# A change to a kernel

A Trainium2 kernel in Tile for eight cores. Each change is traced through the code before it is run; then its result is given, and at the end why.

## The inputs

From the reference program:

~~~python
kernel_name = 'mk_adj_ffn_d1_adj_r2_de0d4d'
~~~

The reference program's inputs, by name, type and shape, before any split over the cores:

~~~text
x: bfloat16 [4096, 128]
adj: bfloat16 [4096, 4096]
L0_gnn_neigh_W: bfloat16 [128, 128]
L0_gnn_lin_W: bfloat16 [128, 256]
L0_ffn_ln1_w: bfloat16 [128]
L0_ffn_ln2_w: bfloat16 [128]
L0_ffn_wq: bfloat16 [128, 128]
L0_ffn_wk: bfloat16 [64, 128]
L0_ffn_wv: bfloat16 [64, 128]
L0_ffn_wo: bfloat16 [128, 128]
L0_ffn_router_w: bfloat16 [8, 128]
L0_ffn_w1: bfloat16 [8, 341, 128]
L0_ffn_w2: bfloat16 [8, 128, 341]
L0_ffn_w3: bfloat16 [8, 341, 128]
~~~

## The kernel

This version passes the check below. Parts that the changes do not touch are left out, as marked.

~~~python
import numpy as np
from contextlib import ExitStack
import concourse.bass as bass
import concourse.tile as tile
from concourse import mybir
from concourse.masks import make_identity
BF = mybir.dt.bfloat16
F32 = mybir.dt.float32
FR = mybir.dt.float32r
I32 = mybir.dt.int32
ACTF = mybir.ActivationFunctionType
OP = mybir.AluOpType
AX = mybir.AxisListType
N = 4096
C = 128
NT = 512
HD = 32
NE = 8
HID = 341
GROUPS = [list(range(8))]
SUB = [(0, 114), (114, 114), (228, 113)]
def input_shard_spec():
    return {}
def _tables():
# ... lines 25 to 29 left out
    for r in range(8):
        cs[r, :, 0, :] = np.tile(cos[r::8].T, (4, 1))
        cs[r, :, 1, :] = np.tile(sin[r::8].T, (4, 1))
# ... lines 33 to 40 left out
def kernel(tc, ins, outs):
# ... lines 42 to 48 left out
    def rsqrt(pool, v, n, tag):
        y = pool.tile([128, n], F32, tag=tag + "y", name=tag + "y")
        nc.gpsimd.tensor_tensor(y[:], v, mhalf[0][:, 0:n], op=OP.pow)
        return y
    mhalf = []
    with ExitStack() as es:
        cp = es.enter_context(tc.sbuf_pool(name="const", bufs=1))
        wk_ = es.enter_context(tc.sbuf_pool(name="work", bufs=2))
        ident = cp.tile([128, 128], BF, name="ident")
        ident32 = cp.tile([128, 128], F32, name="ident32")
        fold = cp.tile([128, 64], BF, name="fold")
        maskf = cp.tile([128, 19], F32, name="maskf")
        ln1 = cp.tile([128, 1], BF, name="ln1")
        ln2 = cp.tile([128, 1], BF, name="ln2")
        ln1f = cp.tile([128, 1], F32, name="ln1f")
        ln2f = cp.tile([128, 1], F32, name="ln2f")
        W1T = cp.tile([128, NE * HID + 1], BF, name="W1T")
        W3T = cp.tile([128, NE * HID + 1], BF, name="W3T")
        W2T = cp.tile([114, 24, C], BF, name="W2T")
        adjw = cp.tile([128, 512], BF, name="adjw")
        WoA = cp.tile([64, 4, 130], F32, name="WoA")
        RwT = cp.tile([128, 8], F32, name="RwT")
        Qst = cp.tile([97, 4, 2, 304], FR, name="Qst")
        snd = [cp.tile([128, 384], FR, name=f"snd{i}") for i in range(2)]
        x1 = cp.tile([128, 4, C], F32, name="x1")
        xnr = cp.tile([128, 4, C], F32, name="xnr")
        KG = [cp.tile([128, 8, 384], FR, name="KG")] * 2
# ... lines 76 to 78 left out
        nw = gpe.tile([128, C], BF, name="nw")
        lw = gpe.tile([128, 2 * C], BF, name="lw")
        wq = gpe.tile([128, C], BF, name="wq")
        wkv = gpe.tile([128, C], BF, name="wkv")
        wo = gpe.tile([128, C], BF, name="wo")
        rw = gpe.tile([8, C], BF, name="rw")
        xo = gpe.tile([128, 4, C], BF, name="xo")
        WqT = gpe.tile([128, 2, C], FR, name="WqT")
        WkT = gpe.tile([128, 2, C], FR, name="WkT")
        WvT = gpe.tile([128, C], FR, name="WvT")
        L1T = gpe.tile([128, C], F32, name="L1T")
        L2T = gpe.tile([128, C], F32, name="L2T")
        nwc = gpe.tile([128, C], F32, name="nwc")
        MM = gpe.tile([128, 129], F32, name="MM")
        cs = gpe.tile([128, 2, NT], F32, name="cs")
        w1n = gpe.tile([128, 22, C], BF, name="w1n")
        w3n = gpe.tile([128, 22, C], BF, name="w3n")
        w2n = gpe.tile([128, NE, HID + 1], BF, name="w2n")
        xzf = gpe.tile([128, 4, C], F32, name="xzf")
        fo = gpe.tile([128, 4, C], F32, name="fo")
        foS = gpe.tile([128, 4, C], FR, name="foS")
        foT = gpe.tile([128, 4, C], F32, name="foT")
        fA = gae.tile([128, 32, C], FR, name="fA")
        adj_t = [gae.tile([128, N], BF, name=f"adj{b}") for b in range(4)]
# ... lines 103 to 105 left out
        mhalf.append(cp.tile([128, 4], F32, name="mhalf"))
# ... lines 107 to 109 left out
        def load_adj(b):
            for hf in range(2):
                nc.sync.dma_start(
                    out=adj_t[b][:, 2048 * hf:2048 * hf + 2048],
                    in_=adjv[bass.ds(pid, 1), b, :, 2048 * hf:2048 * hf + 2048].rearrange("o p j -> (o p) j"))
# ... lines 115 to 123 left out
        gate = gpe.tile([1, 4], F32, name="gate")
        nwl = gpe.tile([128, 1], F32, name="nwl")
# ... lines 126 to 129 left out
        chk = cp.tile([128, 20], F32, name="chk")
        ones1 = cp.tile([128, 1], F32, name="ones1")
        flag = cp.tile([1, 1], I32, name="flag")
# ... lines 133 to 141 left out
        st = gpe.tile([128, 4, 6], F32, name="st")
# ... lines 143 to 145 left out
        dm = gpe.tile([128, 4], F32, name="dm")
        mean = gpe.tile([128, 4], F32, name="mean")
        var = gpe.tile([128, 4], F32, name="var")
# ... lines 149 to 155 left out
        rs = gpe.tile([128, 4], F32, name="rs")
        rh = gpe.tile([128, 4], F32, name="rh")
        rt = gpe.tile([128, 4], F32, name="rt")
        nc.vector.tensor_scalar(rh[:], var[:], -0.5, None, op0=OP.mult)
        nc.vector.tensor_scalar(rs[:].bitcast(I32), var[:].bitcast(I32), -0.5, float(0x5F3759DF), op0=OP.mult, op1=OP.add)
        for _ in range(2):
# ... lines 162 to 191 left out
        bankf = [lambda: ppe.tile([128, 512], F32, tag="mi", name="mi", bufs=3),
                 lambda: ppe.tile([128, 1024], BF, tag="tr", name="tr", bufs=3)]
        def bank():
            return bankf[0]()
        def trbank():
            return bankf[1]()
        ats = {}
        nev = [0]
        def T(P, g, i):
            if i == 0:
                ats[P, g] = gae.tile([128, 8, 2, 128], FR, tag="at", name="at", bufs=5)
# ... lines 203 to 208 left out
            src = pt[:].rearrange("p (a b) -> p a b", a=8)
            if P == 0 and nev[0] % 2 == 1:
                nc.vector.tensor_copy(at[:, :, i, :], src)
            else:
# ... lines 213 to 215 left out
        def M(P, g):
            if g == 0:
                pAs[P] = ppe.tile([128, 512], F32, tag="A", name="pA", bufs=2)
            at = ats.pop((P, g))
            for m in range(8):
                k = 8 * g + m
                nc.tensor.matmul(pAs[P][:, 0:256], lhsT=fA[:, k, :], rhs=at[:, m].rearrange("p i t -> p (i t)"),
                                 start=(k == 0), stop=(k == 31))
        def smalls1():
            p = trbank()
            nc.tensor.transpose(p[:, 0:128], lw[:, 0:128], ident[:])
            nc.tensor.transpose(p[:, 128:256], lw[:, 128:256], ident[:])
            nc.scalar.copy(L1T[:], p[:, 0:128])
            nc.scalar.copy(L2T[:], p[:, 128:256])
            pm = bank()
            nc.tensor.matmul(pm[:, 0:128], lhsT=nwc[:], rhs=L2T[:], start=True, stop=True)
            nc.scalar.copy(MM[:, 0:128], pm[:, 0:128])
        def smalls2():
# ... lines 234 to 249 left out
        def smalls3():
            p = trbank()
            nc.tensor.transpose(p[:, 0:128], wo[:], ident[:])
            nc.tensor.transpose(p[0:128, 128:136], rw[:], ident[0:8, 0:8])
            for h in range(4):
                nc.scalar.copy(WoA[0:32, h, 0:128], p[32 * h:32 * h + 32, 0:128])
            nc.scalar.copy(RwT[:], p[:, 128:136])
        def ownf1():
            p = bank()
            for b in range(4):
                nc.tensor.transpose(p[:, 128 * b:128 * b + 128], fo[:, b, :], ident32[:])
            nc.scalar.copy(foT[:].rearrange("p b c -> p (b c)"), p[:])
        def ownf2():
            pz = bank()
            for b in range(4):
                nc.tensor.matmul(pz[:, 128 * b:128 * b + 128], lhsT=foT[:, b, :], rhs=L1T[:], start=True, stop=True)
            nc.vector.tensor_tensor(xzf[:].rearrange("p b c -> p (b c)"), xo[:].rearrange("p b c -> p (b c)"), pz[:], op=OP.add)
        ATs = {}
        def evac_A(P):
            ATs[P] = wk_.tile([128, 2, 128], F32, tag="AT", name="AT")
            nc.vector.tensor_copy(ATs[P][:].rearrange("p i t -> p (i t)"), pAs.pop(P)[:, 0:256])
        xnf = {}
        def chain(P, qfirst):
            bs = (2 * P, 2 * P + 1)
            AT = ATs[P]
            pz = bank()
            pzv = pz[:].rearrange("p (i w) -> p i w", i=2)
            for i in range(2):
                nc.tensor.matmul(pzv[:, i, 0:129], lhsT=AT[:, i, :], rhs=MM[:], start=True, stop=True)
            rd = wk_.tile([128, 2], F32, tag="rd", name="rd")
            nc.vector.tensor_scalar(rd[:], pzv[:, :, 128], 1.0, None, op0=OP.add)
            nc.vector.reciprocal(rd[:], rd[:])
            s6 = wk_.tile([128, 2, 6], F32, tag="s6", name="s6")
            mv = wk_.tile([128, 2, 2], F32, tag="mv", name="mv")
            va = wk_.tile([128, 2, 2], F32, tag="va", name="va")
# ... lines 285 to 291 left out
            nc.vector.tensor_scalar(va[:, 1, :], mv[:, :, 1], 1.0 + 1e-6, 1e-11, op0=OP.mult, op1=OP.add)
            yield
            r2 = rsqrt(wk_, va[:].rearrange("p a b -> p (a b)"), 4, "rb")
            ops = []
            hb = wk_.tile([128, 2, C], F32, tag="hb", name="hb")
# ... lines 297 to 302 left out
            else:
                for f in ops:
                    f()
                    yield
            def xn():
                for i, b in enumerate(bs):
                    nc.gpsimd.tensor_scalar(xnr[:, b, :], x1[:, b, :], mv[:, i, 0:1], r2[:, i:i + 1], op0=OP.subtract, op1=OP.mult)
            xnf[P] = xn
            yield
            p = bank()
            for i in range(2):
                nc.tensor.transpose(p[:, 128 * i:128 * i + 128], hb[:, i, :], ident32[:])
            hT = wk_.tile([128, 2, 256], FR, tag="hT", name="hT")
# ... lines 316 to 318 left out
            def proj(dst, w):
                for l in range(2):
                    nc.tensor.matmul(dst, lhsT=w, rhs=hT[:, l, :], start=(l == 0), stop=(l == 1))
            yield
            tb = slice(256 * P, 256 * P + 256)
            def kpart():
# ... lines 325 to 332 left out
                t1 = wk_.tile([128, 256], F32, tag="t1", name="t1", bufs=1)
                t2 = wk_.tile([128, 256], F32, tag="t2", name="t2", bufs=1)
# ... lines 335 to 343 left out
            def qpart():
# ... lines 345 to 348 left out
                q1 = wk_.tile([128, 256], F32, tag="q1", name="q1", bufs=1)
                q2 = wk_.tile([128, 256], F32, tag="q2", name="q2", bufs=1)
                qh = wk_.tile([128, 256], FR, tag="qh", name="qh", bufs=1)
                yield
                nc.vector.tensor_tensor(q1[:], pqv[:, 0, :], cs[:, 0, tb], op=OP.mult)
                yield
                nc.vector.tensor_tensor(q2[:], pqv[:, 1, :], cs[:, 1, tb], op=OP.mult)
                yield
                nc.vector.tensor_tensor(q1[:], q1[:], q2[:], op=OP.add)
                yield
                nc.vector.tensor_copy(qh[:], q1[:])
                for h in range(4):
# ... lines 361 to 364 left out
                    else:
                        for k in range(2):
                            nc.sync.dma_start(out=Qst[32 * k:32 * k + 32, h, P, 0:256].bitcast(F32), in_=qh[hs, :].bitcast(F32))
                yield
                for h in range(4):
                    hs = slice(32 * h, 32 * h + 32)
                    nc.vector.tensor_tensor(Qst[64:96, h, P, 0:256], q1[hs, :], qh[hs, :].bitcast(F32), op=OP.subtract)
                    yield
            for f in ((qpart, kpart) if qfirst else (kpart, qpart)):
                r = f()
                if r is not None:
                    yield from r
                else:
                    yield
        wprep = []
        wcopy = [nc.scalar.copy]
        for (t, TT) in ((w1n, W1T), (w3n, W3T)):
            for g in range(3):
                def f(t=t, TT=TT, g=g):
                    nk = min(8, 22 - 8 * g)
                    pw = trbank()
                    for m in range(nk):
                        nc.tensor.transpose(pw[:, 124 * m:124 * m + 124], t[0:124, 8 * g + m, :], ident[0:124, 0:124])
                    dst = TT[:, 0:NE * HID].rearrange("c (p k) -> c k p", k=22)[:, 8 * g:8 * g + nk, :]
                    wcopy[0](dst, pw[:, 0:124 * nk].rearrange("c (k p) -> c k p", p=124))
                wprep.append(f)
        for g in range(3):
            def f(g=g):
                pw = trbank()
                for m in range(8):
                    u = 8 * g + m
                    e, j = divmod(u, 3)
                    o, n = SUB[j]
                    nc.tensor.transpose(pw[0:114, 128 * m:128 * m + 128], w2n[:, e, o:o + 114], ident[:])
                wcopy[0](W2T[:, 8 * g:8 * g + 8, :].rearrange("p a b -> p (a b)"), pw[0:114, :])
            wprep.append(f)
        def gather(i):
            with tc.collective(replica_groups=GROUPS, shared_outs=[KG[i][:]], sems=1) as cc:
                (recv,) = cc.sems
                inc = cc.remote_dma_broadcast_einops(KG[i][:], snd[i][:], remote_sem=recv,
                                                     repeat="R p f -> S p R f")
                cc.wait_inc(recv, inc, acquire=[KG[i][:]])
        man = tc.manual_schedule(engines={mybir.EngineType.PE})
        man.__enter__()
        for g in range(4):
            T(0, g, 0)
        smalls1()
        for g in range(4):
            T(0, g, 1)
        ownf1()
        smalls2()
        M(0, 0)
        M(0, 1)
        M(0, 2)
        T(1, 0, 0)
        M(0, 3)
        evac_A(0)
        ownf2()
        T(1, 1, 0)
        ch = chain(0, False)
        next(ch)
        next(ch)
        T(1, 2, 0)
        T(1, 3, 0)
        T(1, 0, 1)
        T(1, 1, 1)
        M(1, 0)
        next(ch)
        T(1, 2, 1)
        next(ch)
        M(1, 1)
        T(1, 3, 1)
        gather(0)
        next(ch)
        xnf[0]()
        smalls3()
        M(1, 2)
        M(1, 3)
        man.__exit__(None, None, None)
        man = tc.manual_schedule(engines={mybir.EngineType.PE, mybir.EngineType.DVE, mybir.EngineType.Activation,
                                          mybir.EngineType.Pool})
        man.__enter__()
        for _ in range(4):
            next(ch)
        evac_A(1)
        next(ch)
        next(ch)
        pp.__exit__(None, None, None)
        ga.__exit__(None, None, None)
        ap_ = es.enter_context(tc.sbuf_pool(name="att", bufs=1, side="right", reuse_waits="tile"))
        Vst = ap_.tile([128, 32, 2, 64], FR, name="Vst")
        KV = ap_.tile([97, 2, 32, 128], FR, name="KV")
        VR = ap_.tile([128, 16, 128], BF, name="VR")
        nc.gpsimd.memset(Vst[:, :, :, 32:64].bitcast(F32), 1.0)
        def relayout(i, c0, c1, e0, e1):
            for g in range(2):
                kvcopy(i, g, c0, c1, e0, e1)
        def kvcopy(i, g, c0, c1, e0, e1):
            src = KG[i][:, :, 0:256].rearrange("p r (c i) -> p c r i", i=16)
            kd = KV[:, g, 16 * i:16 * i + 16, :].rearrange("p c (r i) -> p c r i", i=16)
            e0(kd[0:64, c0:c1], src[64 * g:64 * g + 64, c0:c1])
            e1(kd[64:96, c0:c1], src[64 * g:64 * g + 32, c0:c1])
        def vlayout(i, eng):
            vs = KG[i][:, :, 256:384].bitcast(BF).rearrange("p r (c i) -> p c r i", i=16)
            vd = VR[:].rearrange("p c (r i) -> p c r i", i=16)
            eng(vd, vs)
        al = es.enter_context(tc.sbuf_pool(name="attL", bufs=1, reuse_waits="tile"))
        every = [[al.tile([128, 8, C], BF, name=f"every{i}{b}") for b in range(2)] for i in range(2)]
        scale = float(1.0 / np.sqrt(np.float32(HD)))
        acc = [al.tile([128, 2, C], F32, name=f"acc{i}") for i in range(2)]
        acp = [al.tile([128, 2, C], F32, name=f"acp{i}") for i in range(2)]
        flatT = [al.tile([128, 256], BF, name=f"flatT{i}") for i in range(2)]
        wgt = [al.tile([128, 2, 8], F32, name=f"wgt{i}") for i in range(2)]
        olT = [al.tile([64, 4, 256], F32, name=f"olT{i}") for i in range(2)]
        msks = [al.tile([128, 2, 8], F32, name=f"msk{i}") for i in range(2)]
        ths = [al.tile([128, 2, 8], F32, name=f"th{i}") for i in range(2)]
        lgs = [al.tile([128, 2, 8], F32, name=f"lg{i}") for i in range(2)]
        x2s = [al.tile([128, 2, C], F32, name=f"x2{i}") for i in range(2)]
        def post_z(hf, b, alloc):
            x2 = x2s[hf]
            rl = chk[:, 8 * hf:8 * hf + 8].rearrange("p (b h) -> p b h", b=2)
            zs = []
            for g in range(2):
                z = alloc[0]()
                zv = z[:].rearrange("p (i w) -> p i w", i=2)
                zs.append(zv)
                for i in range(2):
                    h = 2 * g + i
                    nc.tensor.matmul(zv[:, i, 0:129], lhsT=olT[hf][:, h, 128 * b:128 * b + 128], rhs=WoA[:, h, 0:129],
                                     start=True, stop=True)
            for g in range(2):
                nc.vector.reciprocal(rl[:, b, 2 * g:2 * g + 2], zs[g][:, :, 128])
            for h in range(4):
                nc.vector.scalar_tensor_tensor(x2[:, b, :], zs[h // 2][:, h % 2, 0:128], rl[:, b, h:h + 1],
                                               xnr[:, 2 * hf + b, :] if h == 0 else x2[:, b, :], op0=OP.mult, op1=OP.add)
            yield
        def post(hf, alloc, tanh):
            bs = slice(2 * hf, 2 * hf + 2)
            x2 = x2s[hf]
            if not tanh:
                nc.gpsimd.tensor_tensor(acc[hf][:], x1[:, bs, :], x2[:], op=OP.add)
            sq = wk_.tile([128, 2, C], F32, tag="sq", name="sq", bufs=1)
            ssq = chk[:, 16 + 2 * hf:18 + 2 * hf]
            if tanh:
                for b in range(2):
                    nc.scalar.activation(sq[:, b, :], x2[:, b, :], ACTF.Square, accum_out=ssq[:, b:b + 1])
                yield
                nc.gpsimd.tensor_scalar(ssq, ssq, 1.0 / 128, 1e-6, op0=OP.mult, op1=OP.add)
                rr = rsqrt(wk_, ssq, 2, "rc")
                nc.gpsimd.tensor_tensor(acc[hf][:], x1[:, bs, :], x2[:], op=OP.add)
                yield
            else:
                for b in range(2):
                    nc.vector.scalar_tensor_tensor(sq[:, b, :], x2[:, b, :], 1.0, x2[:, b, :], op0=OP.mult, op1=OP.mult,
                                                   accum_out=ssq[:, b:b + 1])
                nc.vector.tensor_scalar(ssq, ssq, 1.0 / 128, 1e-6, op0=OP.mult, op1=OP.add)
                rr = rsqrt(wk_, ssq, 2, "rc")
            fl = wk_.tile([128, 2, C], F32, tag="fl", name="fl", bufs=1)
            for b in range(2):
                nc.vector.tensor_scalar(fl[:, b, :], x2[:, b, :], rr[:, b:b + 1], None, op0=OP.mult)
            done = checks.pop()() if checks and tanh else None
            for _ in range(1 if tanh else 4):
                yield
            pf = alloc[0]()
            for b in range(2):
                nc.tensor.transpose(pf[:, 128 * b:128 * b + 128], fl[:, b, :], ident32[:])
            fT = wk_.tile([128, 256], F32, tag="fT", name="fT", bufs=1)
            nc.vector.tensor_scalar(fT[:], pf[:, 0:256], ln2f[:, 0:1], None, op0=OP.mult)
            (nc.gpsimd if tanh else nc.vector).tensor_copy(flatT[hf][:], fT[:])
            if done:
                done()
            yield
            pl = alloc[0]()
            plv = pl[:, 0:16].rearrange("p (b e) -> p b e", b=2)
            for b in range(2):
                nc.tensor.matmul(plv[:, b, :], lhsT=fT[:, 128 * b:128 * b + 128], rhs=RwT[:], start=True, stop=True)
            mx = wk_.tile([128, 2], F32, tag="mx", name="mx")
            lg = lgs[hf]
            t8 = wk_.tile([128, 2, 8], F32, tag="t8", name="t8")
            bc = lambda t: t.unsqueeze(2).to_broadcast([128, 2, 8])
            nc.vector.tensor_reduce(mx[:], plv, axis=AX.X, op=OP.max)
            if tanh:
                yield
            nc.vector.tensor_tensor(lg[:], plv, bc(mx[:]), op=OP.subtract)
            th = ths[hf]
            nc.scalar.activation(th[:], lg[:], ACTF.Tanh if tanh else ACTF.Exp, scale=0.5 if tanh else 1.0)
            yield "logits"
            msk = msks[hf]
            nu = wk_.tile([128, 2, 8], F32, tag="nu", name="nu")
            zs = wk_.tile([128, 2], F32, tag="zs", name="zs")
            den = wk_.tile([128, 2], F32, tag="den", name="den")
            t8s = [lambda b=b: nc.vector.max(t8[:, b, :], lg[:, b, :]) for b in range(2)]
            mks = [lambda: nc.vector.tensor_tensor(msk[:], lg[:], t8[:, :, 1:2].to_broadcast([128, 2, 8]), op=OP.is_ge)]
            to_exp = [
                lambda: nc.vector.tensor_scalar(nu[:], th[:], -1.0, 1.0, op0=OP.mult, op1=OP.add),
                lambda: nc.vector.reciprocal(nu[:], nu[:]),
                lambda: nc.vector.scalar_tensor_tensor(th[:], th[:], 1.0, nu[:], op0=OP.add, op1=OP.mult),
            ]
            ops = [f for p in zip(to_exp, t8s + mks) for f in p] if tanh else t8s + mks
            ops += [
                lambda: nc.vector.tensor_reduce(zs[:], th[:], axis=AX.X, op=OP.add),
                lambda: nc.vector.tensor_tensor(th[:], th[:], msk[:], op=OP.mult),
                lambda: nc.vector.tensor_reduce(den[:], th[:], axis=AX.X, op=OP.add),
                lambda: nc.vector.scalar_tensor_tensor(den[:], zs[:], 1e-9, den[:], op0=OP.mult, op1=OP.add),
                lambda: nc.vector.reciprocal(den[:], den[:]),
                lambda: nc.vector.tensor_tensor(wgt[hf][:], th[:], bc(den[:]), op=OP.mult),
            ]
            for f in ops:
                f()
                if tanh:
                    yield
            yield
        posts = []
        checks = []
        alloc = [None]
        def step_posts():
            if posts:
                if next(posts[0], 1) == 1:
                    posts.pop(0)
        with tc.psum_pool(name="psS", bufs=2, reuse_waits="tile") as pp:
            O = [[None, None], [None, None]]
            Ov = [[None, None], [None, None]]
            def open_O(q):
                for g in range(2):
                    O[g][q] = pp.tile([128, 512], F32, tag=f"O{g}{q}", name=f"O{g}{q}", bufs=1)
                    Ov[g][q] = O[g][q][0:64, :].rearrange("p (h t) -> p h t", h=2)
            def mbank(tags):
                n_ = [0]
                def f(dt=F32):
                    n_[0] ^= 1
                    return pp.tile([128, 512 if dt == F32 else 1024], dt, tag=tags[n_[0]], name="xb", bufs=1)
                return f
            early, late = mbank(("O01", "O11")), mbank(("O00", "O10"))
            alloc[0] = late
            bankf[:] = [early, lambda: early(BF)]
            def keep_warm(n):
                S = pp.tile([128, 2, 512], F32, tag="S", name="Sw")
                for k in range(n):
                    nc.tensor.matmul(S[:, k % 2, :], lhsT=ident[:], rhs=adjw[:], start=True, stop=True)
            def vprep(i, eng):
                for hf in range(2):
                    pv = late()
                    pv8 = pv[:].rearrange("p (c w) -> p c w", c=8)
                    for c in range(8):
                        nc.tensor.matmul(pv8[:, c, :], lhsT=VR[:, 8 * hf + c, :], rhs=fold[:], start=True, stop=True)
                    c0 = 16 * i + 8 * hf
                    eng(Vst[:, c0:c0 + 8, :, 0:32], pv8.rearrange("p c (g d) -> p c g d", g=2))
            def diag(hf):
                b = 16 * hf
                cm = [(b + c, 2) for c in range(0, 8, 2)] + [(b + c, 4) for c in range(8, 16, 4)]
                return [(hf, c, m, g) for (c, m) in cm for g in range(2)]
# ... lines 616 to 620 left out
            def span(hf, c):
                lo = max(0, c - 16 * hf) * 16
                return lo, 256 - lo
            def emit_S(it):
                hf, c0, m, g = it
                S = pp.tile([128, 2, 512], F32, tag="S", name="S")
                Sv = S[:].rearrange("p a w -> p (a w)").rearrange("p (d h w) -> p d h w", d=m, h=2)
                for d in range(m):
                    lo, _ = span(hf, c0 + d)
                    n = span(hf, c0)[1]
                    nc.tensor.matmul(Sv[:, d, :, 0:n], lhsT=KV[0:96, g, c0 + d, :], rhs=Qst[0:96, 2 * g:2 * g + 2, hf, lo:lo + n],
                                     start=True, stop=True)
                return Sv
            def emit_exp(it, Sv):
                hf, c0, m, g = it
                n = span(hf, c0)[1]
                P = al.tile([128, 1024], FR, tag="P", name="P", bufs=4)
# ... lines 638 to 646 left out
            def mask_P(Pv, m):
                Pd = Pv[:, :, :, 0:16].rearrange("p d h w -> p (d h) w")
                nc.vector.scalar_tensor_tensor(Pd, Pd.bitcast(F32), 1e30, maskf[:, 0:16].unsqueeze(1).to_broadcast([128, 2 * m, 16]),
                                               op0=OP.min, op1=OP.mult)
            def emit_PV(it, Pv):
                hf, c0, m, g = it
                for d in range(m):
                    c = c0 + d
                    lo, n = span(hf, c)
                    nc.tensor.matmul(Ov[g][hf][:, :, lo:256], lhsT=Vst[:, c, g, :], rhs=Pv[:, d, :, 0:n],
                                     start=(c == 0), stop=(c == 16 * hf + 15), skip_group_check=True)
            def evac_ol(q, j0, j1, act=False):
                for g in range(2):
                    (nc.scalar.copy if act and g else nc.vector.tensor_copy)(olT[q][:, 2 * g:2 * g + 2, j0:j1], Ov[g][q][:, :, j0:j1])
            cv, ca, cg = nc.vector.tensor_copy, nc.scalar.copy, nc.gpsimd.tensor_copy
            bankf[:] = [late, lambda: late(BF)]
            bankf[:] = [early, lambda: early(BF)]
            ch1 = chain(1, True)
            next(ch1)
            bankf[:] = [late, lambda: late(BF)]
            wprep.pop(0)()
            wprep.pop(0)()
            keep_warm(5)
            next(ch)
            kvcopy(0, 0, 0, 4, ca, ca)
            kvcopy(0, 1, 0, 4, cv, cg)
            vlayout(0, cv)
            next(ch)
            bankf[1] = lambda: pp.tile([128, 2, 512], F32, tag="S", name="Sx")[:].rearrange("p a w -> p (a w)").bitcast(BF)
            wprep.pop(0)()
            bankf[:] = [early, lambda: early(BF)]
            S_ = {0: emit_S(items[0])}
            for _ in range(3):
                next(ch1)
            vprep(0, cv)
            S_[1] = emit_S(items[1])
            next(ch1)
            kvcopy(0, 0, 4, 8, cv, cg)
            kvcopy(0, 1, 4, 8, cv, cg)
            kvcopy(0, 0, 8, 16, cv, cg)
            kvcopy(0, 1, 8, 16, cv, cg)
            open_O(0)
            prevP = None
            for i, it in enumerate(items):
                if i == nA:
                    for _ in ch1:
                        pass
                    gather(1)
                    xnf[1]()
                    wcopy[0] = nc.vector.tensor_copy
                    man.__exit__(None, None, None)
                    open_O(1)
                    bankf[:] = [late, lambda: late(BF)]
                Pv = emit_exp(it, S_.pop(i))
                if i in sch:
                    for _ in range(sch[i]):
                        next(ch1)
                if i in (7, 8, 9):
                    wcopy[0] = nc.vector.tensor_copy
                    wprep.pop(0)()
                if i == nA + 6:
                    relayout(1, 0, 16, nc.vector.tensor_copy, nc.gpsimd.tensor_copy)
                    vlayout(1, nc.vector.tensor_copy)
                if i == nA + 9:
                    vprep(1, nc.vector.tensor_copy)
                if i + 2 < len(items):
                    S_[i + 2] = emit_S(items[i + 2])
                if i > 0:
                    emit_PV(items[i - 1], prevP)
                prevP = Pv
                if i == nA:
                    evac_ol(0, 0, 256)
                    posts += [post_z(0, 0, alloc), post_z(0, 1, alloc), post(0, alloc, False)]
                elif i > 0 and items[i - 1] == (1, 22, 2, 1):
                    evac_ol(1, 0, 128)
                elif i > nA + 6 and i % 2 == 0 and wprep:
                    wprep.pop(0)()
                else:
                    step_posts()
            while wprep:
                wprep.pop(0)()
            while posts:
                step_posts()
            man = tc.manual_schedule(engines={mybir.EngineType.PE, mybir.EngineType.DVE, mybir.EngineType.Activation,
                                              mybir.EngineType.Pool})
            man.__enter__()
            warm = al.tile([114, 512], BF, tag="sa", name="warm", bufs=3)
            nc.scalar.activation(warm[0:1, 0:1], prevP[0:1, 0, 0, 0:1].bitcast(F32), ACTF.Silu)
            emit_PV(items[-1], prevP)
            evac_ol(1, 128, 256, True)
            for _ in post_z(1, 0, alloc):
                pass
        res = cp.tile([128, 4, C], BF, name="res")
        ov = out.rearrange("(b p r) c -> p b r c", b=4, p=128, r=8)
        with tc.psum_pool(name="psM", bufs=6, reuse_waits="tile") as pp:
            def ab():
                return pp.tile([128, 512], F32, tag="ab", name="ab")
            alloc[0] = ab
            ybs = {}
            def W2(hf, u, hh, k):
                e, j = divmod(u, 3)
                n = SUB[j][1]
                if j == 0:
                    ybs[e] = pp.tile([128, 512], F32, tag="y", name="yb", bufs=2)
                yb = ybs[e]
                for b in range(2):
                    nc.tensor.matmul(yb[:, 128 * b:128 * b + 128], lhsT=hh[0:n, k, 128 * b:128 * b + 128],
                                     rhs=W2T[0:n, u, :], start=(j == 0 and b == 0), stop=(j == 2),
                                     skip_group_check=True)
                if j == 2:
                    if e == NE - 1:
                        for b in range(2):
                            nc.vector.scalar_tensor_tensor(res[:, 2 * hf + b, :], yb[:, 128 * b:128 * b + 128], wgt[hf][:, b, e:e + 1],
                                                           acc[hf][:, b, :], op0=OP.mult, op1=OP.add)
                    elif e in on_dve[hf]:
                        for b in range(2):
                            nc.vector.scalar_tensor_tensor(acc[hf][:, b, :], yb[:, 128 * b:128 * b + 128], wgt[hf][:, b, e:e + 1],
                                                           acc[hf][:, b, :], op0=OP.mult, op1=OP.add)
                        if e == 5:
                            nc.gpsimd.tensor_tensor(acc[hf][:], acc[hf][:], acp[hf][:], op=OP.add)
                    else:
                        ysc = acp[hf] if e == 0 else al.tile([128, 2, C], F32, tag="ysc", name="ysc", bufs=3)
                        def scale_y(b):
                            nc.scalar.activation(ysc[:, b, :], yb[:, 128 * b:128 * b + 128], ACTF.Identity, scale=wgt[hf][:, b, e:e + 1])
                            if e > 0 and b == 1:
                                nc.gpsimd.tensor_tensor(acp[hf][:], acp[hf][:], ysc[:], op=OP.add)
                        later.extend([lambda: scale_y(0), lambda: scale_y(1)])
                        if e == 4:
                            while later:
                                later.pop(0)()
            on_dve = ((5, 6), (5, 6))
            later = []
            def moe(hf):
                pend = []
                def w2_pair(p):
                    W2(hf, p[0], p[1], 0)
                    W2(hf, p[0] + 1, p[1], 1)
                for pr_ in range(12):
                    if hf == 0 and pr_ == 5:
                        next(p1[0])
                    last = pr_ == 11
                    pa, pb = ab(), ab()
                    pav = pa[0:114].rearrange("p (k t) -> p k t", k=2)
                    pbv = pb[0:114].rearrange("p (k t) -> p k t", k=2)
                    order = [(0, k) for k in range(2)] + [(1, k) for k in range(2)]
                    if last:
                        order = [(i, k) for k in range(2) for i in range(2)]
                    for (i, k) in order:
                        e, j = divmod(2 * pr_ + k, 3)
                        ho = e * HID + SUB[j][0]
                        nc.tensor.matmul((pav, pbv)[i][:, k, :], lhsT=(W1T, W3T)[i][:, ho:ho + 114], rhs=flatT[hf][:],
                                         start=True, stop=True)
                    sa = al.tile([114, 512], BF, tag="sa", name="sa", bufs=3)
                    hh = al.tile([114, 2, 256], BF, tag="hh", name="hh", bufs=4)
                    pieces = [slice(0, 256), slice(256, 512)] if last else [slice(0, 512)]
                    hv = hh[:].rearrange("p k t -> p (k t)")
                    for sl in pieces:
                        nc.scalar.activation(sa[:, sl], pa[0:114, sl], ACTF.Silu)
                    for _ in range(len(later)):
                        later.pop(0)()
                    if hf == 0 and pr_ == 3:
                        p1.append(post(1, alloc, True))
                        next(p1[0])
                    if hf == 0 and pr_ == 7:
                        next(p1[0])
                    if hf == 0 and last:
                        assert next(p1[0]) == "logits"
                    if len(pend) >= 2:
                        w2_pair(pend.pop(0))
                    if hf == 1:
                        for _ in range((9, 1, 1, 1, 1)[min(pr_, 4)]):
                            next(p1[0], None)
                    for sl in pieces:
                        nc.vector.tensor_tensor(hv[:, sl], sa[:, sl], pb[0:114, sl], op=OP.mult)
                    if hf == 0 and pr_ == 1:
                        for _ in post_z(1, 1, alloc):
                            pass
                    if hf == 0 and pr_ == 3:
                        next(p1[0])
                    if hf == 0 and pr_ == 10:
                        bads.append(nc.values_load(flag[0:1, 0:1], min_val=0, max_val=2560))
                    if hf == 0 and pr_ == 9:
                        next(p1[0])
                    pend.append((2 * pr_, hh))
                for p in pend:
                    w2_pair(p)
            def check_flag():
                g1 = wk_.tile([128, 20], F32, tag="g1", name="g1")
                ct = wk_.tile([128, 1], F32, tag="ct", name="ct")
                nc.vector.tensor_scalar(g1[:], chk[:], 2e-30, None, op0=OP.is_ge)
                nc.vector.scalar_tensor_tensor(g1[:], chk[:], 1e30, g1[:], op0=OP.is_le, op1=OP.mult, accum_out=ct[:])
                def total():
                    pc = ab()
                    nc.tensor.matmul(pc[0:1, 0:1], lhsT=ct[:], rhs=ones1[:], start=True, stop=True)
                    nc.vector.tensor_copy(flag[:], pc[0:1, 0:1])
                return total
            def true_max_rows():
                ki = al.tile([128, 1024], I32, tag="P", name="ki", bufs=4)
                kneg = [al.tile([128, 1024], F32, tag="P", name="kneg", bufs=4)]
                thr = wk_.tile([128, 4], F32, tag="thr", name="thr")
                nc.gpsimd.memset(KV[96:97].bitcast(F32), 1.0)
                nc.gpsimd.iota(ki[:], pattern=[[128, 8], [1, 8], [8, 16]], base=0, channel_multiplier=0)
                nc.vector.tensor_copy(kneg[0][:], ki[:])
                nc.vector.tensor_scalar(kneg[0][:], kneg[0][:], -0.5, -1e30, op0=OP.add, op1=OP.mult)
                nc.vector.tensor_scalar(thr[:, 0:1], maskf[:, 18:19], 1e30, None, op0=OP.mult)
                with tc.For_i(0, 4, 1) as h:
                    for b in range(4):
                        ng = 2 * b + 2
                        qs = slice(128 * (b % 2), 128 * (b % 2) + 128)
                        mxg = wk_.tile([128, 8], F32, tag="mxg", name="mxg")
                        qc = WkT[0:96, 1, :]
                        nc.gpsimd.tensor_copy(qc, Qst[0:96, bass.ds(h, 1), b // 2, qs].rearrange("p o t -> p (o t)"))
                        for q in range(ng):
                            S = ab()
                            nc.tensor.matmul(S[:], lhsT=qc,
                                             rhs=KV[0:96, bass.ds(h // 2, 1), 4 * q:4 * q + 4, :].rearrange("p o c k -> p (o c k)"),
                                             start=True, stop=True)
                            if q >= 2 * b:
                                o = 512 * (q - 2 * b)
                                Sm = al.tile([128, 1024], F32, tag="P", name="Sm", bufs=4)
                                nc.vector.scalar_tensor_tensor(Sm[:, 0:512], kneg[0][:, o:o + 512], thr[:, 0:1], S[:],
                                                               op0=OP.add, op1=OP.min)
                                nc.vector.tensor_reduce(mxg[:, q:q + 1], Sm[:, 0:512], axis=AX.X, op=OP.max)
                            else:
                                nc.vector.tensor_reduce(mxg[:, q:q + 1], S[:], axis=AX.X, op=OP.max)
                        mxr = wk_.tile([128, 1], F32, tag="mxr", name="mxr")
                        nc.vector.tensor_reduce(mxr[:], mxg[:, 0:ng], axis=AX.X, op=OP.max)
                        pr = ab()
                        nc.tensor.matmul(pr[0:1, 0:128], lhsT=mxr[:], rhs=ident32[:], start=True, stop=True)
                        nc.vector.tensor_scalar(Qst[96:97, bass.ds(h, 1), b // 2, qs].rearrange("p o t -> p (o t)"),
                                                pr[0:1, 0:128], -1.0, None, op0=OP.mult)
            def safe_attention():
                wi = al.tile([128, 1024], I32, tag="P", name="wi", bufs=4)
                W = al.tile([128, 1024], F32, tag="P", name="W", bufs=4)
                nc.gpsimd.iota(wi[:], pattern=[[8, 1024]], base=-4096, channel_multiplier=0)
                nc.vector.tensor_copy(W[:], wi[:])
                nc.vector.tensor_scalar(W[:], W[:], maskf[:, 17:18], None, op0=OP.is_ge)
                z64 = WkT[:, 0, 0:64]
                nc.gpsimd.memset(z64.bitcast(F32), 0.0)
                Oa = [[ab() for _ in range(2)] for _ in range(2)]
                for g in range(2):
                    for hf in range(2):
                        Ov[g][hf] = Oa[g][hf][0:64, :].rearrange("p (h t) -> p h t", h=2)
                def flush(first):
                    for g in range(2):
                        for hf in range(2):
                            nc.tensor.matmul(Oa[g][hf][0:64, :], lhsT=z64[0:96, :], rhs=KV[0:96, 0, 0:4, :].rearrange("p c k -> p (c k)"),
                                             start=first, stop=not first, skip_group_check=True)
                flush(True)
                with tc.For_i(0, 32, 1) as c:
                    kc = WqT[0:97]
                    vc = WvT[:].rearrange("p (g d) -> p g d", g=2)
                    nc.gpsimd.tensor_copy(kc.unsqueeze(2), KV[:, :, bass.ds(c, 1), :])
                    nc.gpsimd.tensor_copy(vc.unsqueeze(1), Vst[:, bass.ds(c, 1), :, :])
                    for hf in range(2):
                        for g in range(2):
                            P = al.tile([128, 1024], FR, tag="P", name="P2", bufs=4)
                            Pv = P[:, 0:512].rearrange("p (h w) -> p h w", h=2)
                            S = pp.tile([128, 512], F32, tag="y", name="S2", bufs=2)
                            Sv = S[:].rearrange("p (h w) -> p h w", h=2)
                            nc.tensor.matmul(Sv[:], lhsT=kc[:, g, :], rhs=Qst[:, 2 * g:2 * g + 2, hf, 0:256], start=True, stop=True)
                            nc.scalar.activation(P[:, 0:512], S[:], ACTF.Exp, scale=scale)
                            nc.vector.scalar_tensor_tensor(
                                Pv, Pv.bitcast(F32), 1e30,
                                W[:, bass.ds(512 + 256 * hf - 16 * c, 256)].unsqueeze(1).to_broadcast([128, 2, 256]),
                                op0=OP.min, op1=OP.mult)
                            nc.tensor.matmul(Ov[g][hf][:], lhsT=vc[:, g, :], rhs=Pv, start=False, stop=False, skip_group_check=True)
                flush(False)
                for hf in range(2):
                    evac_ol(hf, 0, 256)
            def safe_z():
                for hf in range(2):
                    nc.gpsimd.tensor_copy(x2s[hf][:], xnr[:, 2 * hf:2 * hf + 2, :])
                with tc.For_i(0, 4, 1) as h:
                    for hf in range(2):
                        oc = wk_.tile([128, 256], F32, tag="fT", name="oc", bufs=1)
# ... lines 923 to 925 left out
                        for b in range(2):
                            nc.tensor.matmul(zv[:, b, 0:129], lhsT=oc[0:64, 128 * b:128 * b + 128],
                                             rhs=WoA[:, bass.ds(h, 1), 0:129].rearrange("p o w -> p (o w)"), start=True, stop=True)
                        rl = wk_.tile([128, 2], F32, tag="mx", name="rl")
                        nc.vector.reciprocal(rl[:], zv[:, :, 128])
# ... lines 931 to 933 left out
            def safe_moe():
                with tc.For_i(0, NE, 1) as e:
                    y = pp.tile([128, 512], F32, tag="y", name="ys", bufs=2)
                    for j in range(3):
                        n = SUB[j][1]
                        pab = [ab(), ab()]
                        for (dst, WT) in zip(pab, (W1T, W3T)):
                            nc.tensor.matmul(dst[0:n, 0:256], lhsT=WT[:, bass.ds(e * HID + SUB[j][0], n)], rhs=flatT[0][:],
                                             start=True, stop=True)
                        sa = al.tile([114, 512], BF, tag="sa", name="sa", bufs=3)
                        nc.scalar.activation(sa[0:n, 0:256], pab[0][0:n, 0:256], ACTF.Silu)
                        hh = al.tile([114, 2, 256], BF, tag="hh", name="hh", bufs=4)
                        nc.vector.tensor_tensor(hh[0:n, 0, :], sa[0:n, 0:256], pab[1][0:n, 0:256], op=OP.mult)
                        for b in range(2):
                            nc.tensor.matmul(y[:, 128 * b:128 * b + 128], lhsT=hh[0:n, 0, 128 * b:128 * b + 128],
                                             rhs=W2T[0:n, bass.ds(3 * e + j, 1), :].rearrange("p o c -> p (o c)"),
                                             start=(j == 0 and b == 0), stop=(j == 2), skip_group_check=True)
                    for b in range(2):
                        nc.vector.scalar_tensor_tensor(acc[0][:, b, :], y[:, 128 * b:128 * b + 128],
# ... lines 953 to 955 left out
            for hf in range(2):
                moe(hf)
                if hf == 0:
                    wb = ab()
                    for _ in range(2):
                        nc.tensor.matmul(wb[:], lhsT=ident[:], rhs=adjw[:], start=True, stop=True)
                man.__exit__(None, None, None)
                if hf == 0:
                    assert not checks
                    with tc.If(bads[0] < 2560, preferred_fallthrough_block=False):
                        true_max_rows()
                        safe_attention()
                        safe_z()
                        posts += [post(0, alloc, False)]
                        while posts:
                            step_posts()
                        for what in post(1, alloc, True):
                            if what == "logits":
                                break
                        safe_moe()
                        nc.vector.tensor_copy(res[:, 0:2, :], acc[0][:])
                        warm = al.tile([114, 512], BF, tag="sa", name="warm", bufs=3)
# ... lines 978 to 990 left out
~~~

## The check

Each version is built for the chip and then run in the instruction-level simulator with its race detector on. The run must end, and the outputs must be finite and agree with the reference within bounds. A version can fail by a data race, a semaphore race, a deadlock, NaN or inf, wrong values, a read of memory that it has not written, or a refusal by the build. The simulator fills memory that was never written with NaN and refuses most reads of bytes that still belong to an earlier tile. Tile gives a tile its slot at its first write; tiles of one tag take their slots in the order in which the code first writes them, while other ready work may be reordered; a deadlock over slots is found when the kernel is built. The race detector takes semaphore waits and drains, with what follows from them, as order. Queue order serves between TensorE's matmuls and transposes, except in the row-tile case below; on another engine it does not order a compute instruction's write after an earlier compute instruction's read, whatever the distance. It also counts as data races, when nothing orders them, two engines on one PSUM bank and 32-partition quadrant, reads included; two matmuls from different row tiles of one tiling mode into one bank and quadrant; and two Pool instructions in which different Q7 cores both read or both write the same 16 partitions, the cores being counted from each operand's start partition. A wait on an engine's compute instruction covers its earlier compute instructions. Most reads of SBUF or PSUM bytes last written under another tensor's name are refused, padding included.

## Change 1, to the kernel above

~~~diff
--- before.py
+++ after.py
@@ -480,7 +480,7 @@
         ths = [al.tile([128, 2, 8], F32, name=f"th{i}") for i in range(2)]
         lgs = [al.tile([128, 2, 8], F32, name=f"lg{i}") for i in range(2)]
         x2s = [al.tile([128, 2, C], F32, name=f"x2{i}") for i in range(2)]
-        def post_z(hf, b, alloc):
+        def post_z(hf, b, alloc, fine=False):
             x2 = x2s[hf]
             rl = chk[:, 8 * hf:8 * hf + 8].rearrange("p (b h) -> p b h", b=2)
             zs = []
@@ -497,6 +497,8 @@
             for h in range(4):
                 nc.vector.scalar_tensor_tensor(x2[:, b, :], zs[h // 2][:, h % 2, 0:128], rl[:, b, h:h + 1],
                                                xnr[:, 2 * hf + b, :] if h == 0 else x2[:, b, :], op0=OP.mult, op1=OP.add)
+                if fine and h < 3:
+                    yield
             yield
         def post(hf, alloc, tanh):
             bs = slice(2 * hf, 2 * hf + 2)
@@ -734,8 +736,9 @@
             nc.scalar.activation(warm[0:1, 0:1], prevP[0:1, 0, 0, 0:1].bitcast(F32), ACTF.Silu)
             emit_PV(items[-1], prevP)
             evac_ol(1, 128, 256, True)
-            for _ in post_z(1, 0, alloc):
-                pass
+            z10 = post_z(1, 0, alloc, True)
+            for _ in range(4):
+                next(z10)
         res = cp.tile([128, 4, C], BF, name="res")
         ov = out.rearrange("(b p r) c -> p b r c", b=4, p=128, r=8)
         with tc.psum_pool(name="psM", bufs=6, reuse_waits="tile") as pp:
@@ -774,7 +777,7 @@
                         if e == 4:
                             while later:
                                 later.pop(0)()
-            on_dve = ((5, 6), (5, 6))
+            on_dve = ((5, 6), (2, 5, 6))
             later = []
             def moe(hf):
                 pend = []
@@ -819,8 +822,12 @@
                     for sl in pieces:
                         nc.vector.tensor_tensor(hv[:, sl], sa[:, sl], pb[0:114, sl], op=OP.mult)
                     if hf == 0 and pr_ == 1:
-                        for _ in post_z(1, 1, alloc):
-                            pass
+                        z11 = post_z(1, 1, alloc, True)
+                        next(z11)
+                        next(z11)
+                    if hf == 0 and pr_ == 2:
+                        next(z11)
+                        next(z11)
                     if hf == 0 and pr_ == 3:
                         next(p1[0])
                     if hf == 0 and pr_ == 10:
~~~

### Trace

1. The hunks, in order.
 - `post_z` gains `fine=False`. With `fine`, it yields after h = 0, 1 and 2, as well as at the end. It touches `x2s[hf]`, `chk` columns and two tiles from `alloc[0]()`.
 - The call for (1, 0) becomes `z10` with four `next` calls, inside pool psS.
 - `on_dve` for half 1 becomes `(2, 5, 6)`. Expert 2 of half 1 moves from ACT plus Pool (`ysc`, `acp[1]`) to DVE (`acc[1]`).
 - The call for (1, 1) in `moe(0)` is split: two `next` calls at pr_ = 1 and two at pr_ = 2. It touches PSUM tag "ab" (6 bufs), `x2s[1]` and `chk[:, 12:16]`.

2. Counting the fine yields. The first `next` runs both allocations, four matmuls, both reciprocals and h = 0, then stops at `if fine and h < 3`. The second runs h = 1 and the third h = 2. The fourth runs h = 3, where `h < 3` is false, and stops at the final `yield`. Four calls therefore emit every instruction, and no `StopIteration` can be raised. The default `fine=False` leaves `post_z(0, 0, alloc)` and `post_z(0, 1, alloc)` with their one yield, so `step_posts` takes the same number of steps.

3. `z10`. All four calls are consecutive and nothing is emitted between them, so the instruction stream equals that of the old loop. The generator stays suspended at its last yield, but its tiles have no further accessor, and the language generates a release from a tile's accessors. All accesses lie before the exit of psS. The alloc there is `late`, read at the first `next`, as before. This hunk changes no instruction.

4. `z11`: does the name exist at pr_ = 2? It is a local of `moe`, set at `hf == 0 and pr_ == 1` and used at `hf == 0 and pr_ == 2` of the same call. In `moe(1)` neither branch runs.

5. `z11`: is `x2s[1][:, 1, :]` finished before it is read? h = 2 and h = 3 are now emitted at the end of pr_ = 2, after the `hv` product. The first readers are in `post(1, alloc, True)`, created at pr_ = 3: `nc.scalar.activation(sq[:, b, :], x2[:, b, :], ACTF.Square, ...)` in its first `next`, and Pool's `acc[hf] = x1 + x2` in the second, also at pr_ = 3. Both come after all four pieces in program order, so Tile records the read after the write and places the waits. The `chk` columns 12 to 15 are written at the first `next` by `nc.vector.reciprocal(rl[...], zs[g][:, :, 128])`. `check_flag` reads `chk` in post's third `next`, at pr_ = 5 (`if hf == 0 and pr_ == 5`). Order holds.

6. `z11`: could the longer life of the two z tiles starve tag "ab"? First writes in code order, six slots:
 - pr_0: pa, pb take two (slots 0, 1).
 - pr_1: pa, pb take 2, 3; the two z tiles take 4, 5.
 - pr_2: pa, pb need two. Slots 0, 1 come free with the `hv` product of pr_0, which is emitted earlier on DVE. No dependence on z is needed.
 - pr_3: pa, pb take 2, 3, free after `hv` of pr_1.
 - pr_4: pa, pb need two; 4, 5 come free after h = 1 (first z) and h = 3 (second z), both emitted on DVE at pr_2.
 
 Would DVE wait on PE in a way that closes a cycle? DVE at pr_2 runs `hv` (needs pb of pr_2 and ACT's `sa`), then h = 2 and h = 3, which need only z matmuls issued on PE at pr_1. Even if PE's pr_4 matmuls waited on them, nothing that they wait for sits behind pr_4 on PE. The later ab users (`pf`, `pc`, `pl`) begin at pr_7, well after the z tiles are released. No cycle.

7. PSUM banks during the split. Each "ab" tile is one 2 KiB bank and psM holds 6 + 2 = 8 tiles. While z's second bank waits to be read in pr_2, PE writes pa/pb (other tiles) and `W2` pair 0 into a "y" tile. The language gives two live tiles no shared bank, so DVE reading z and PE writing elsewhere do not collide.

8. Values between h = 1 and h = 2. `x2[:, b, :]` is accumulated on DVE only. The intervening DVE work writes `hh`, and the intervening ACT work writes `sa`; neither touches `x2s[1]`, `rl` or the z tiles. Same-engine read after write across the pieces is not safe by queue order alone: the Trainium skill's VectorE page says the DRAIN does not make it safe. Here Tile generates the semaphore from the tile access history, so the chain is ordered.

9. Expert 2 on DVE: is `wgt[1]` written before it is read? The W2 pair p is emitted at pr_ = p + 2. Expert 2 is u = 6, 7, 8; u = 8 is in pair 4, so it closes at pr_ = 6 and, unlike the deferred `later` path, reads `wgt[1]` at once. After "logits", `post(1)` has 6 + 6 = 12 ops, one per `next`. The tuple `(9, 1, 1, 1, 1)[min(pr_, 4)]` gives 9 at pr_0, the 10th at pr_1, the 11th at pr_2 and the 12th (`wgt[hf] = th * bc(den)`) at pr_3. The read at pr_6 is three trips later. For expert 0, u = 2 closes at pr_3 before the 12th op, but it is not in `on_dve` and its lambdas run at pr_4, unchanged.

10. Expert 2: is `acc[1]` initialised and still correctly combined? Its writer is Pool's `x1 + x2` at pr_3 of `moe(0)`. In the guarded block `post(1, alloc, True)` rewrites it before `moe(1)`. Then DVE adds expert 2 at pr_6, expert 5 at pr_10 (u = 17, pair 8), Pool adds `acp[1]` immediately after, expert 6 follows, and expert 7 writes `res`. `acp[1]` now gets expert 0 (initial write, `ysc = acp[hf] if e == 0`) and experts 1, 3, 4. The `later` flush at e = 4 (u = 14, pr_9) precedes the Pool addition at e = 5. All eight experts are counted once; only the fp32 summation order moves.

11. Expert 2: slots and legality. Tag "y" has 2 bufs: expert 4 starts at u = 12 (pair 6, pr_8) and needs expert 2's slot, released by DVE at pr_6. Expert 3 starts at u = 9 in pr_6, right after the DVE reads are emitted; it needs expert 1's slot, whose ACT scaling ran at pr_5. `ysc` gets one tile fewer on 3 bufs. The instruction has one PSUM tensor input (`yb`), an SBUF pointer scalar and an SBUF `acc`, in fp32: within the PSUM page's limit of one PSUM tensor input per VectorE instruction. In manual order at pr_6, DVE waits for u = 8 on PE, whose `hh` came from DVE at pr_4. No cycle.

12. Left-out lines: the rest of `safe_moe` and the code after line 978, which must re-enter `man` for half 1, are not shown. `safe_moe` uses half 0 buffers in its printed part, and the diff gives it nothing new.

13. Weighing. No step leaves a fault standing. The riskiest new access is DVE's immediate read of `wgt[1]` for expert 2 at pr_6, closed by `(9, 1, 1, 1, 1)[min(pr_, 4)]`, which puts its writer at pr_3. Next is the longer life of the z tiles, closed by the six bufs of "ab" and the reuse no earlier than pr_4. The forecast is a pass.

Verdict before the run: it passes the check (chance of passing: 93 in 100).

### Result

The version passed the check.

## Why change 1 passed

A near version deadlocked:

~~~text
concourse.bass_interp.DeadlockException: Deadlock detected!
Core 0, ins I-1294, BassTilePoolBoundary (release boundary of pool psS) from kernel.py::586 deadlocked waiting for instruction I-1309, InstTensorScalarPtr from kernel.py::498 to complete in instruction I-1294
Core 0, ins I-1294, BassTilePoolBoundary (release boundary of pool psS) from kernel.py::586 deadlocked waiting for instruction I-2397, BassTileRelease from test.py::544 to start in instruction I-1294
[cut]
~~~

From that version to this one:

~~~diff
--- before.py
+++ after.py
@@ -738,5 +738,5 @@
             evac_ol(1, 128, 256, True)
             z10 = post_z(1, 0, alloc, True)
-            for _ in range(3):
+            for _ in range(4):
                 next(z10)
         res = cp.tile([128, 4, C], BF, name="res")
@@ -822,6 +822,4 @@
                     for sl in pieces:
                         nc.vector.tensor_tensor(hv[:, sl], sa[:, sl], pb[0:114, sl], op=OP.mult)
-                    if hf == 0 and pr_ == 0:
-                        next(z10)
                     if hf == 0 and pr_ == 1:
                         z11 = post_z(1, 1, alloc, True)
~~~

The fragile place is where half 1's first `post_z` crosses the end of pool psS. `z10` takes its two z tiles from `late`, so they live in psS, and the last instruction to read them is the h = 3 `scalar_tensor_tensor`. The code closes the matter with `for _ in range(4):` and `next(z10)`, which sit inside the `with tc.psum_pool(name="psS", ...)` block: three pieces stop at `if fine and h < 3`, and the fourth call emits h = 3 before the pool ends.

The near version called `next` three times there and put the fourth in `moe(0)` at `pr_ == 0`, after the pool's exit. Its message says that I-1294, the release boundary of psS, waited for I-1309, an `InstTensorScalarPtr` from `post_z`, and for a tile release, I-2397. Line 498 is the `scalar_tensor_tensor` of `post_z`, and I-1309 is numbered after the boundary, so it is the moved h = 3, the only piece of `z10` emitted after psS. The boundary needs every psS tile released, and the release needs a reader that comes, in the manually scheduled stream, behind work on the next pool's tiles (here the `hv` product of pr_0, which reads psM tiles, and psM needs the banks of psS). That rule comes from the message together with the code.

`z11` may be split because its tiles come from psM's "ab", and psM stays open through `moe`.

For expert 2, the twelfth op of `post(1, alloc, True)` writes `wgt[1]` at pr_ = 3 of `moe(1)`, before the read at pr_ = 6.

On a chip. No chip run of this version is shown, and a pass in the simulator leaves that open.

The trace in hindsight. The forecast was right. Step 3 decided it: all four `next` calls lie before psS exits, so every access to the z tiles does too. It settled that in one sentence, and step 13 ranked expert 2 and "ab" reuse above it, although the near version's failure lay at the pool boundary. Steps 5, 9 and 10 and the conclusion of step 6 hold when recounted: readers of `x2s[1]` begin at pr_ = 3, "ab" has six slots, and 9 + 1 + 1 + 1 gives the twelve ops. One detail of step 6 is false: it puts both h = 1 and h = 3 at pr_2, but the first two `next(z11)` calls emit h = 0 and h = 1 at pr_1, and only h = 2 and h = 3 come at pr_2. Both z tiles are still read before their slots are reused, so the conclusion stands. Step 12 left the code after the guarded block open; the pass settles that nothing there broke this build and simulation.

To carry over. When a generator that reads pool tiles is split into pieces, check that the piece with the last tile access is still emitted before that pool's `with` block ends, especially under a manual schedule.
